# A change to a kernel

A Trainium2 kernel in Tile for eight cores. Each change is traced through the code before it is run; then its result is given, and at the end why.

## The inputs

From the reference program:

~~~python
kernel_name = 'mk_seq_preln_d2_jaxref_r4_9938b0'
~~~

The reference program's inputs, by name, type and shape, before any split over the cores:

~~~text
L0_attn_x: bfloat16 [4, 1024, 256]
L0_attn_W_qkv: bfloat16 [256, 768]
L0_attn_W_out: bfloat16 [256, 256]
L0_ffn_gate_w: bfloat16 [256, 8]
L0_ffn_gate_b: bfloat16 [8]
L0_ffn_rw1: bfloat16 [8, 256, 512]
L0_ffn_rb1: bfloat16 [8, 512]
L0_ffn_rw2: bfloat16 [8, 256, 512]
L0_ffn_rb2: bfloat16 [8, 512]
L0_ffn_rw3: bfloat16 [8, 512, 256]
L0_ffn_rb3: bfloat16 [8, 256]
L0_ffn_sw1: bfloat16 [2, 256, 512]
L0_ffn_sb1: bfloat16 [2, 512]
L0_ffn_sw2: bfloat16 [2, 256, 512]
L0_ffn_sb2: bfloat16 [2, 512]
L0_ffn_sw3: bfloat16 [2, 512, 256]
L0_ffn_sb3: bfloat16 [2, 256]
L1_attn_wq: bfloat16 [256, 256]
L1_attn_bq: bfloat16 [256]
L1_attn_wk: bfloat16 [256, 256]
L1_attn_bk: bfloat16 [256]
L1_attn_wv: bfloat16 [256, 256]
L1_attn_bv: bfloat16 [256]
L1_attn_wo: bfloat16 [256, 256]
L1_attn_bo: bfloat16 [256]
L1_attn_gamma: bfloat16 [256]
L1_attn_beta: bfloat16 [256]
L1_ffn_gate_w: bfloat16 [256, 8]
L1_ffn_experts: bfloat16 [8, 256, 256]
~~~

## The kernel

This version passes the check below. Parts that the changes do not touch are left out, as marked.

~~~python
import numpy as np
import ml_dtypes
import concourse.bass as bass
import concourse.tile as tile
from concourse import mybir
F32 = mybir.dt.float32
BF = mybir.dt.bfloat16
F16 = mybir.dt.float16
I32 = mybir.dt.int32
ALU = mybir.AluOpType
ACT = mybir.ActivationFunctionType
AX = mybir.AxisListType
P = 128
D = 256
NT = 4
RLMAX = 1e20
NB = 2
def input_shard_spec():
    return {}
def _tables():
    k = np.arange(64)[:, None]
    q = np.arange(128)[None, :]
    rel = q - k
    m = np.where((rel >= 0) & (rel <= 63), 0.0, -30000.0).astype(np.float32)
    m = np.concatenate([m, m], 0)
    mm = np.stack([m, m], 1)
    halo = np.stack([mm if c % 2 == 1 else np.stack([np.full_like(m, -30000.0), m], 1) for c in range(8)])
    m = mm
    sel = np.zeros((24, 8, 128), np.float32)
    for r in range(24):
        sel[r, r % 8, :] = 1.0
    iota8 = np.tile(np.arange(1, 9, dtype=np.float32)[None], (128, 1))
    c = np.arange(192)[None, :]
    p = np.arange(128)[:, None]
    sm = np.where((c > p) & (c <= p + 64), 0.0, -1e30).astype(np.float32)
    smh = np.stack([sm if r % 2 == 1 else np.where(c < 64, -1e30, sm) for r in range(8)]).astype(np.float32)
    return m, halo, sel, iota8, sm, smh
def kernel(tc, ins, outs):
    nc = tc.nc
    out = outs[0][:, :, :]
    ins = {k: v[tuple([slice(None)] * len(v.shape))] for k, v in ins.items()}
    bf = ml_dtypes.bfloat16
    m_np, halo_np, sel_np, iota_np, sm_np, smh_np = _tables()
    d_mask = nc.inline_tensor(m_np.reshape(128, 256).astype(bf), name="tbl_mask")
    d_halo = nc.inline_tensor(halo_np.reshape(8 * 128, 256).astype(bf), name="tbl_halo")
    d_sel = nc.inline_tensor(sel_np.reshape(24, 1024).astype(bf), name="tbl_sel")
    d_sm = nc.inline_tensor(sm_np.astype(bf), name="tbl_sm")
    d_smh = nc.inline_tensor(smh_np.reshape(8 * 128, 192).astype(bf), name="tbl_smh")
    d_iota = nc.inline_tensor(iota_np, name="tbl_iota")
    d_id16 = nc.inline_tensor(np.eye(128, dtype=np.float16), name="tbl_id16")
    d_idbf = nc.inline_tensor(np.eye(128, dtype=np.float32).astype(bf), name="tbl_idbf")
    pid = nc.partition_id()
    pinned = set()
    class InOrder:
        def __init__(self, name):
            self._name = name
        def __getattr__(self, op):
            call = getattr(getattr(nc, self._name), op)
            def issue(*args, **kw):
                r = call(*args, **kw)
                if self._name in pinned:
                    tc.keep_in_program_order(r)
                return r
            return issue
    te, ve, ae = InOrder("tensor"), InOrder("vector"), InOrder("scalar")
    xflat = ins["L0_attn_x"].rearrange("b s d -> (b s) d")
    with (
        tc.sbuf_pool(name="const", bufs=1) as cp,
        tc.sbuf_pool(name="act", bufs=1) as ap_,
        tc.sbuf_pool(name="work", bufs=3) as wp,
    ):
        cur = {}
        def ps_tile(tag, cols, name, dtype=F32):
            pool, spec = cur["p"]
            n, width = spec[tag]
            return pool.tile([P, width * (2 if dtype in (BF, F16) else 1)], dtype, tag=tag, bufs=n, name=name)
        def big(name="big", dtype=F32):
            return ps_tile("S", 0, name, dtype)
        def fp(name="f", dtype=F32, cols=512):
            return ps_tile("F" if "F" in cur["p"][1] else "H", cols, name, dtype)
        def yp(name="y", dtype=F32, cols=512):
            return ps_tile("y", cols, name, dtype) if "y" in cur["p"][1] else fp(name, dtype)
        def ctxp(name="ctx", dtype=F32, cols=512):
            return ps_tile("ctx" if "ctx" in cur["p"][1] else "S", cols, name, dtype)
        def hp(name):
            return ps_tile("H", 0, name) if "H" in cur["p"][1] else big(name)
        LAY0 = {"S": (3, 1024), "F": (1, 512), "y": (1, 512)}
        LAY1 = {"S": (2, 1024), "ctx": (1, 512), "H": (3, 512)}
        LAY3 = {"S": (2, 1536), "F": (1, 512), "ctx": (1, 512)}
        LAY2 = {"S": (2, 1024), "F": (2, 512), "y": (1, 512), "c": (1, 512)}
        x0 = ap_.tile([P, NT, D], BF, name="x0")
        xh = ap_.tile([64, D], BF, name="xh")
        wqkv = cp.tile([P, 2, 768], BF, name="wqkv")
        id16 = cp.tile([P, P], F16, name="id16")
        idbf = cp.tile([P, P], BF, name="idbf")
        mask = cp.tile([P, 2, P], BF, name="mask")
        hmask = cp.tile([P, 2, P], BF, name="hmask")
        wout = cp.tile([P, 2, D], BF, name="wout")
        nc.scalar.dma_start(out=wqkv[:], in_=ins["L0_attn_W_qkv"].rearrange("(k p) n -> p k n", p=P))
        nc.sync.dma_start(out=x0[:], in_=xflat[bass.ds(pid * 512, 512), :].rearrange("(t p) d -> p t d", p=P))
        nc.sync.dma_start(out=xh[:], in_=xflat[bass.ds((pid // 2) * 1024 + 448, 64), :])
# ... lines 102 to 106 left out
        gw0 = cp.tile([P, 2, 8], BF, name="gw0")
        nc.sync.dma_start(out=gw0[:], in_=ins["L0_ffn_gate_w"].rearrange("(k p) n -> p k n", p=P))
        gb0 = cp.tile([P, 8], BF, name="gb0")
        nc.sync.dma_start(out=gb0[:], in_=ins["L0_ffn_gate_b"].unsqueeze(0).broadcast_to([P, 8]))
        brow = cp.tile([80, P], BF, name="brow")
# ... lines 112 to 116 left out
        for e in range(10):
            w12 = cp.tile([P, 2, 2, 512], BF, tag=f"w12_{e}", name=f"w12_{e}")
            W1.append(w12[:, 0])
            W2.append(w12[:, 1])
            W3.append(cp.tile([P, 4, D], BF, name=f"w3_{e}"))
        order = [8, 9] + list(range(8))
        b3 = cp.tile([10, D], BF, name="b3")
        for n_, e in enumerate(order):
            s, i = ("s", e - 8) if e >= 8 else ("r", e)
            nc.sync.dma_start(out=W1[e], in_=ins[f"L0_ffn_{s}w1"][i].rearrange("(k p) n -> p k n", p=P))
# ... lines 127 to 132 left out
        for n in ("wq", "wk", "wv", "wo"):
            wl1[n] = cp.tile([P, 2, D], BF, name=f"l1{n}")
            nc.sync.dma_start(out=wl1[n][:], in_=ins[f"L1_attn_{n}"].rearrange("(k p) n -> p k n", p=P))
        def bcast_row(name, key):
            t = cp.tile([P, D], BF, name=name)
            nc.sync.dma_start(out=t[:], in_=ins[key].unsqueeze(0).broadcast_to([P, D]))
            return t
# ... lines 140 to 142 left out
        bvt = cp.tile([P, P], BF, name="bvt")
# ... lines 144 to 147 left out
        gw1 = cp.tile([P, 2, 8], BF, name="gw1")
        nc.sync.dma_start(out=gw1[:], in_=ins["L1_ffn_gate_w"].rearrange("(k p) n -> p k n", p=P))
        wex = cp.tile([P, 2, 8, D], BF, name="wex")
        for k in range(2):
            nc.sync.dma_start(out=wex[:, k], in_=ins["L1_ffn_experts"][:, k * 128:(k + 1) * 128, :].rearrange("e p n -> p e n"))
        sel = cp.tile([24, 8, P], BF, name="sel")
        nc.sync.dma_start(out=sel[:], in_=d_sel[:, :].rearrange("a (b c) -> a b c", b=8))
        iota8 = cp.tile([P, 8], F32, name="iota8")
        nc.sync.dma_start(out=iota8[:], in_=d_iota[:, :])
        mhalf = cp.tile([P, 1], F32, name="mhalf")
        nc.gpsimd.memset(mhalf[:], -0.5)
        ebase = cp.tile([P, 1, 1], F32, name="ebase")
        nc.gpsimd.memset(ebase[:], float(np.e))
        onesb = cp.tile([P, 1], BF, name="onesb")
        nc.gpsimd.memset(onesb[:], 1.0)
        def issue_after(inst, ref):
            tc.add_manual_dep(inst.ins, ref.ins.name,
                              mybir.DependencyInfo(mybir.DependencyClass.NoSync, mybir.DependencyReason.DATA), reason="issue order")
        def ln_stats(src, n=P, after=None):
            st = wp.tile([P, 6], F32, tag="bnst", name="bnst")
            i_ = ve.bn_stats(out=st[:n], in_=src)
            if after is not None:
                issue_after(i_, after)
            mv = wp.tile([P, 2], F32, tag="mv", bufs=6, name="mv")
            ve.bn_aggr(out=mv[:n], in_=st[:n])
            rs2 = wp.tile([P, 1], F32, tag="rs2", bufs=6, name="rs2")
            ve.tensor_scalar(out=mv[:n, 1:2], in0=mv[:n, 1:2], scalar1=1e-5, scalar2=None, op0=ALU.add)
            nc.gpsimd.tensor_tensor(out=rs2[:n], in0=mv[:n, 1:2], in1=mhalf[:n], op=ALU.pow)
            return mv, rs2
        def ln(dst, src, n=P):
            mv, rs = ln_stats(src, n)
            ve.tensor_scalar(out=dst, in0=src, scalar1=mv[:n, 0:1], scalar2=rs[:n, 0:1],
                                    op0=ALU.subtract, op1=ALU.mult)
        def transp2(dst, src, n=P, eng=None, tile_=None):
            ps = (tile_ or fp)("tp", F16, 1024)
            for k in range(2):
                te.transpose(out=ps[:, k * 128:k * 128 + n], in_=src[:, k * 128:(k + 1) * 128], identity=id16[:n, :n])
            v = ps[:, 0:256].rearrange("p (k t) -> p k t", k=2)[:, :, 0:n]
            (eng or ve.tensor_copy)(out=dst, in_=v)
        wqp = cp.tile([P, 2, 2, 16, 32], BF, name="wqp")
        ve.memset(wqp[:].rearrange("p a b c d -> p (a b c d)").bitcast(mybir.dt.uint32), 0)
        QT = ap_.tile([P, 4, 640], F16, name="QT")
        KT = ap_.tile([P, 4, 576], F16, name="KT")
        ve.memset(QT[:, :, 0:64], 0.0)
        ve.memset(QT[:, :, 576:640], 0.0)
        Vb = ap_.tile([P, 9, 8, 34], F16, name="Vb")
# ... lines 194 to 196 left out
        x1 = ap_.tile([P, NT, D], F32, name="x1")
        def pad_wq():
            for k in range(2):
                for j in range(2):
                    ve.tensor_copy(
                        out=wqp[:, j, k, :, 0:16],
                        in_=wqkv[:, k, j * 256:(j + 1) * 256].rearrange("p (h d) -> p h d", d=16))
        rla = ap_.tile([P, 2, 64], F32, name="rla")
# ... lines 205 to 207 left out
        wgt = ap_.tile([P, NT, 10], F32, name="wgt")
        w16 = ap_.tile([P, NT, 10], F16, name="w16")
        nc.gpsimd.memset(wgt[:, :, 8:10], 0.5)
        nc.gpsimd.memset(w16[:, :, 8:10], 0.5)
        wT = ap_.tile([10, 512], F16, name="wT")
        zT = ap_.tile([P, 2, 576], F16, name="zT")
        z2T = ap_.tile([P, 2, 512], F16, name="z2T")
        oT = ap_.tile([P, 2, 512], F16, name="oT")
        bias = cp.tile([P, 80], F32, name="bias")
        def b1col(e, m):
            i = e * 4 + m if e < 8 else 64 + (e - 8) * 4 + m
            return bias[:, i:i + 1]
        biash = cp.tile([P, 80], F32, name="biash")
        def b1h(e, m):
            i = e * 4 + m if e < 8 else 64 + (e - 8) * 4 + m
            return biash[:, i:i + 1]
        def b2col(e, m):
            i = 32 + e * 4 + m if e < 8 else 72 + (e - 8) * 4 + m
            return bias[:, i:i + 1]
        def l0_proj(pad):
# ... lines 228 to 231 left out
            for (a, n, t), (mv, rs) in zip(srcs, st):
                z = wp.tile([P, D], F16, tag="z", name="z")
# ... lines 234 to 265 left out
        PT = {}
        def l0_scores(kp):
            nkb = 2 if kp < 4 else 1
            for ab in range(2):
# ... lines 270 to 272 left out
                for g2 in range(2):
                    te.matmul(psv[:, g2, 0:nkb], lhsT=idbf[:], rhs=mk[:, 0:nkb].unsqueeze(2).broadcast_to([P, nkb, 2, P]),
                                     start=True, stop=False, skip_group_check=True)
                for b in range(nkb):
                    kb = kp * 2 + b
                    for hh in range(4):
                        for g2 in range(2):
                            g = ab * 2 + g2
                            j = hh % 2
                            te.matmul(
                                psv[64 * j:64 * j + 64, g2, b, hh // 2, :],
                                lhsT=KT[32 * g:32 * g + 32, hh, kb * 64:kb * 64 + 64],
                                rhs=QT[32 * g:32 * g + 32, hh, kb * 64:kb * 64 + 128],
                                start=False, stop=True, skip_group_check=True)
                pt = wp.tile([P, 2, 2, 2, P], BF, tag="pt", bufs=6, name="pt")
                if nkb == 2:
# ... lines 289 to 306 left out
        def l0_pv_safe(t, cv):
            sm = wp.tile([P, 2, 192], F32, tag="sm", bufs=1, name="smask")
            smk = wp.tile([P, 192], BF, tag="smk", bufs=1, name="smk")
# ... lines 310 to 313 left out
            for hp in range(2):
                for g in range(4):
                    ps = fp("ss")[:, 0:384].rearrange("p (j c) -> p j c", j=2)
                    for j in range(2):
                        hh = 2 * hp + j
                        te.matmul(ps[:, j, :], lhsT=QT[32 * g:32 * g + 32, hh, 64 + t * 128:192 + t * 128],
                                         rhs=KT[32 * g:32 * g + 32, hh, t * 128:t * 128 + 192], start=True, stop=True)
                    ve.tensor_tensor(out=sm[:], in0=ps, in1=smk[:].unsqueeze(1).broadcast_to([P, 2, 192]), op=ALU.add)
                    mx_ = wp.tile([P, 2], F32, tag="smx", bufs=2, name="smx")
                    ve.reduce_max(out=mx_[:], in_=sm[:], axis=AX.X)
                    ve.tensor_scalar(out=mx_[:], in0=mx_[:], scalar1=-0.25, scalar2=None, op0=ALU.mult)
                    pq = wp.tile([P, 2, 192], BF, tag="pt", bufs=6, name="pq")
# ... lines 326 to 332 left out
                    pT = wp.tile([P, 3, P], BF, tag="pt", bufs=6, name="pT")
# ... lines 334 to 337 left out
        def l0_out(t, safe=False):
# ... lines 339 to 344 left out
            o = wp.tile([P, D], F16, tag="o", name="o")
# ... lines 346 to 357 left out
            z = wp.tile([P, D], F16, tag="z", name="z")
# ... lines 359 to 363 left out
        def ffn_gate():
            lg = wp.tile([P, NT, 8], F32, tag="lg", bufs=1, name="lg")
            top = wp.tile([P, NT, 8], F32, tag="top", bufs=1, name="top")
# ... lines 367 to 375 left out
            dl = wp.tile([P, NT, 8], F32, tag="dl", bufs=1, name="dl")
            ve.tensor_tensor(out=dl[:], in0=lg[:], in1=top[:, :, 0:1].broadcast_to([P, NT, 8]), op=ALU.subtract)
            state["gexp"] = ae.activation(out=dl[:], in_=dl[:], func=ACT.Exp)
            yield
            ssum = wp.tile([P, NT], F32, tag="ssum", bufs=1, name="ssum")
# ... lines 381 to 385 left out
            ve.tensor_copy(out=w16[:, :, 0:8], in_=wgt[:, :, 0:8])
            ve.tensor_scalar(out=wgt[:, 2:4, NB:8], in0=wgt[:, 2:4, NB:8], scalar1=0.5, scalar2=None, op0=ALU.mult)
            ps = yp("wT", F16, 1024)
            for t in range(NT):
# ... lines 390 to 392 left out
            for hf in range(2):
                ps = (yp if hf else fp)("b3")
                for t in range(2):
                    tt = hf * 2 + t
                    te.matmul(ps[:, t * 256:(t + 1) * 256], lhsT=wT[:, tt * 128:(tt + 1) * 128], rhs=b3[:], start=True, stop=True)
                xv = x1[:, 2 * hf:2 * hf + 2, :].rearrange("p t d -> p (t d)")
                ve.tensor_tensor(out=xv, in0=xv, in1=ps[:], op=ALU.add)
            yield
        def ffn_down(e, hs, n, t0):
            ps = (yp if t0 else fp)("y")
            for t in range(n):
                for m in range(4):
                    te.matmul(ps[:, t * 256:(t + 1) * 256], lhsT=hs[m][:, t0 * 128 + t * 128:t0 * 128 + (t + 1) * 128],
                                     rhs=W3[e][:, m, :], start=(m == 0), stop=(m == 3))
            return ps
        def ffn_add(e, ps, n, tt0):
            for t in range(n):
                tt = tt0 + t
                ve.scalar_tensor_tensor(out=x1[:, tt, :], in0=ps[:, t * 256:(t + 1) * 256],
                                               scalar=wgt[:, tt, e:e + 1], in1=x1[:, tt, :], op0=ALU.mult, op1=ALU.add)
        def ffn_part(experts, c0, w, silu=True, gate=None, mid=None):
            prev = None
            n = w // 256
            late = []
            def finish(e, m, ps, s, h):
                if not silu:
                    th = s
                    ve.tensor_scalar(out=th[:], in0=th[:], scalar1=1.0, scalar2=None, op0=ALU.add)
                    s = wp.tile([P, w], F32, tag="silu", bufs=3, name="s")
                    ve.scalar_tensor_tensor(out=s[:], in0=ps[:, 0:w], scalar=b1col(e, m), in1=th[:],
                                                   op0=ALU.add, op1=ALU.mult)
                ve.scalar_tensor_tensor(out=h[:], in0=ps[:, w:2 * w], scalar=b2col(e, m), in1=s[:],
                                               op0=ALU.add, op1=ALU.mult)
            for e in experts:
                hs = []
                for m in range(4):
                    ps = big("h") if w == 512 or (silu and m % 2) else hp("h")
                    for j, W in enumerate((W1[e], W2[e])):
                        for k in range(2):
                            te.matmul(ps[:, j * w:(j + 1) * w], lhsT=W[:, k, m * 128:(m + 1) * 128],
                                             rhs=z2T[:, k, c0:c0 + w], start=(k == 0), stop=(k == 1))
                    down = prev is not None and m in ((1, 2) if silu else (2, 3))
                    if down:
                        t0 = n * (m - (1 if silu else 2))
                        yps = ffn_down(*prev, n, t0) if not silu else None
                    if not silu:
                        yield
                    h = wp.tile([P, w], BF, tag="glu", bufs=8, name="h")
                    hs.append(h)
                    if silu:
                        s = wp.tile([P, w], BF, tag="silu", bufs=3, name="s")
                        i_ = ae.activation(out=s[:], in_=ps[:, 0:w], func=ACT.Silu, bias=b1col(e, m))
                        if gate is not None and prev is None and m == 0:
                            issue_after(i_, state["gexp"])
                        finish(e, m, ps, s, h)
                        if down:
                            yps = ffn_down(*prev, n, t0)
                    else:
                        s = wp.tile([P, w], F32, tag="tanh", bufs=3, name="th")
                        ae.activation(out=s[:], in_=ps[:, 0:w], func=ACT.Tanh, bias=b1h(e, m), scale=0.5)
                        late.append((e, m, ps, s, h))
                        if len(late) > 1:
                            finish(*late.pop(0))
                    if down:
                        ffn_add(prev[0], yps, n, c0 // 128 + t0)
                    if gate is not None and m == 3:
                        next(gate, None)
                    if not (e == experts[-1] and m == 3):
                        yield
                prev = (e, hs)
            for x in late:
                finish(*x)
            for i in range(2):
                ffn_add(prev[0], ffn_down(*prev, n, n * i), n, c0 // 128 + n * i)
                if mid is not None:
                    mid(c0 // 128 + i)
            yield
        bqk = cp.tile([P, 2, 16], BF, name="bqk")
        w1p = cp.tile([P, 2, 2, 16, 32], BF, name="w1p")
        xnb = ap_.tile([P, NT, D], F32, name="xnb")
        z3T = ap_.tile([P, 2, 512], F16, name="z3T")
        c1T = ap_.tile([P, 2, 512], F16, name="c1T")
        z4T = ap_.tile([P, 2, 512], F16, name="z4T")
        x3 = x1
        QL = [ap_.tile([P, 8, 2, 64], F16, name=f"Q1_{i}") for i in range(2)]
        KL = [ap_.tile([P, 8, 2, 64], F16, name=f"K1_{i}") for i in range(2)]
        VL = [ap_.tile([P, 4, 8, 17], F16, name=f"V1_{i}") for i in range(2)]
        CN = {}
        zs = {}
        state = {}
        Y = [ap_.tile([P, 8, D], F16, name=f"Y{t}") for t in range(2)]
        def l1_qk(hf, ih, j):
            dst = (QL if j == 0 else KL)[hf]
            ps = big("qk1") if state.get("first") else fp("qk1")
            for c2 in range(2):
                for i in range(4):
                    for k in range(2):
                        for g in range(4):
                            te.matmul(
                                ps[32 * g:32 * g + 32, (i * 2 + c2) * 64:(i * 2 + c2 + 1) * 64],
                                lhsT=w1p[:, j, k, c2 * 8 + ih * 4 + i, :],
                                rhs=z3T[:, k, hf * 256 + g * 64:hf * 256 + (g + 1) * 64],
                                start=(k == 0), stop=(k == 1), tile_position=(0, 32 * g))
                if c2 == 0:
                    yield
            state["ev"] = ve.tensor_tensor(
                out=dst[:, ih * 4:ih * 4 + 4],
                in0=ps[:, 0:512].rearrange("p (i c t) -> p i c t", i=4, c=2),
                in1=bqk[:, j].rearrange("p (c i) -> p i c", c=2)[:, ih * 4:ih * 4 + 4].unsqueeze(3).broadcast_to([P, 4, 2, 64]),
                op=ALU.add)
            yield
        def l1_v(hf):
            ps = fp("v1")
            for hq in range(4):
                h = hf * 4 + hq
                for c2 in range(2):
                    for k in range(2):
                        te.matmul(ps[64 * c2:64 * c2 + 64, hq * 128:(hq + 1) * 128],
                                         lhsT=z3T[:, k, h * 64:(h + 1) * 64], rhs=wl1["wv"][:, k, c2 * 128:(c2 + 1) * 128],
                                         start=(k == 0), stop=(k == 1))
            for hq in range(4):
                ve.tensor_tensor(
                    out=VL[hf][:, hq, :, 0:16],
                    in0=ps[:, hq * 128:(hq + 1) * 128].rearrange("p (i d) -> p i d", i=8),
                    in1=bvt[:].rearrange("p (i d) -> p i d", i=8), op=ALU.add)
            yield
        def l1_ln(t):
            mv, rs = ln_stats(x1[:, t, :])
            z = wp.tile([P, D], F16, tag="z", name="z")
            ve.tensor_scalar(out=z[:], in0=x1[:, t, :], scalar1=mv[:, 0:1], scalar2=rs[:, 0:1],
                                    op0=ALU.subtract, op1=ALU.mult)
            zs[t] = (z, mv, rs)
        def l1_pre(hf, wait=0):
            for _ in range(wait):
                yield
            for t in (2 * hf, 2 * hf + 1):
                transp2(z3T[:, :, t * 128:(t + 1) * 128], zs[t][0], tile_=(lambda *a: big(a[0], F16)) if state.get("first") else None,
                        eng=ae.copy if state.get("first") else None)
                yield
            yield from l1_qk(hf, 0, 0)
            yield from l1_qk(hf, 0, 1)
            state["s", hf] = True
            yield
            for t in (2 * hf, 2 * hf + 1):
                _, mv, rs = zs[t]
                i_ = ve.tensor_scalar(out=xnb[:, t, :], in0=x1[:, t, :], scalar1=mv[:, 0:1], scalar2=rs[:, 0:1],
                                             op0=ALU.subtract, op1=ALU.mult)
                issue_after(i_, state["ev"])
                nc.gpsimd.tensor_tensor(out=xnb[:, t, :], in0=xnb[:, t, :], in1=bo[:], op=ALU.add)
                nc.gpsimd.tensor_tensor(out=x1[:, t, :], in0=x1[:, t, :], in1=beta[:], op=ALU.add)
            yield from l1_v(hf)
            yield from l1_qk(hf, 1, 1)
            state["k", hf] = True
            yield from l1_qk(hf, 1, 0)
            state["q", hf] = True
        def l1_norm(hf, qh, g0, g1, cv):
            rl = rl1.rearrange("p (h t) (a i) -> p h (t a) i", h=2, a=2)[:, hf, g0:g1, qh * 4:qh * 4 + 4]
            ve.reciprocal(out=rl, in_=cv[:, g0:g1, :, 16])
            ve.tensor_tensor(out=CN[hf][:, g0:g1, qh * 4:qh * 4 + 4, :], in0=cv[:, g0:g1, :, 0:16],
                                    in1=rl.unsqueeze(3).broadcast_to([P, g1 - g0, 4, 16]), op=ALU.mult)
        def new_cn(hf):
            CN[hf] = wp.tile([P, 4, 8, 16], F16, tag="cn", bufs=2, name="cn")
        def l1_attn(hf, bg, main=None, rate=1.0):
            units = [(qh, kt, g) for qh in range(2) for kt in range(8) for g in range(4)]
            nu = 4 if main else 3
            groups = [units[i:i + nu] for i in range(0, len(units), nu)]
            ctx = {}
            acc = 0
            new_cn(hf)
            def need(key):
                while key not in state:
                    step(bg)
            def pv(grp, pt):
                for n, (qh, kt, g) in enumerate(grp):
                    first = qh not in ctx
                    if first:
                        ctx[qh] = ctxp("ctx1")[:, 0:272].rearrange("p (g i c) -> p g i c", g=4, i=4)
                    cv = ctx[qh]
                    for i in range(4):
                        te.matmul(cv[:, g, i, :], lhsT=pt[n][:, i * 128:(i + 1) * 128],
                                         rhs=VL[hf][:, g, kt, :],
                                         start=(first and i == 0), stop=(kt == 7),
                                         skip_group_check=True)
                    if kt == 7 and g == 3:
                        l1_norm(hf, qh, 0, 4, cv)
            pend = []
            for grp in groups:
                qh, kt, g = grp[-1]
                need(("s", hf))
                if kt >= 4:
                    need(("k", hf))
                if qh:
                    need(("q", hf))
                nt = 2 if nu == 4 else 3
                sp = [big("s1") for _ in range(0, len(grp), nt)]
                for n, (qh, kt, g) in enumerate(grp):
                    state["after"] = te.matmul(
                        sp[n // nt][:, n % nt * 512:(n % nt + 1) * 512],
                        lhsT=KL[hf][32 * g:32 * g + 32, kt].rearrange("p c t -> p (c t)"),
                        rhs=QL[hf][32 * g:32 * g + 32, qh * 4:qh * 4 + 4].rearrange("p i c t -> p (i c t)"),
                        start=True, stop=True)
                pts = []
                for n in range(0, len(grp), nt):
                    w = min(nt, len(grp) - n)
                    pt = wp.tile([P, 3, 512], BF, tag="pt", bufs=6, name="p1")
                    ae.activation(out=pt[:, 0:w].rearrange("p n q -> p (n q)"), in_=sp[n // nt][:, 0:w * 512], func=ACT.Exp, scale=0.25)
                    pts += [pt[:, i] for i in range(w)]
                pend.append((grp, pts))
                acc += rate
                while main and acc >= 1:
                    acc -= 1
                    step(main)
                    step(main)
                    if not main:
                        bg.append(l1_pre(1, 2))
                if len(pend) > (1 if nu == 4 else 2):
                    pv(*pend.pop(0))
                step(bg)
                if nu == 4:
                    step(bg)
            while main:
                step(main)
                if not main:
                    bg.append(l1_pre(1, 1))
            for x in pend:
                pv(*x)
        def l1_y(t, n=4, eng=ae.copy):
            for q in range(8 // n):
                ps = big("y1") if n == 4 else fp("y1")
                for e2 in range(n // 2):
                    for k in range(2):
                        i_ = te.matmul(ps[:, e2 * 512:(e2 + 1) * 512], lhsT=z4T[:, k, t * 128:(t + 1) * 128],
                                              rhs=wex[:, k, q * n + e2 * 2:q * n + e2 * 2 + 2, :].rearrange("p e n -> p (e n)"),
                                              start=(k == 0), stop=(k == 1))
                        if "after" in state:
                            issue_after(i_, state["after"])
                eng(out=Y[t][:, q * n:q * n + n, :].rearrange("p e n -> p (e n)"), in_=ps[:, 0:n * 256])
                yield
        def l1_attn_safe():
            for hf in range(2):
                new_cn(hf)
                Q1, K1, V1 = QL[hf], KL[hf], VL[hf]
                for qh in range(2):
                    cv = ctxp("ctxs")[:, 0:272].rearrange("p (g i c) -> p g i c", g=4, i=4)
                    for g, i4 in [(g, i4) for g in range(4) for i4 in range(4)]:
                        i = qh * 4 + i4
                        sp = big("ss1")
                        for n in range(2):
                            te.matmul(
                                sp[:, n * 512:(n + 1) * 512],
                                lhsT=Q1[32 * g:32 * g + 32, i].rearrange("p c t -> p (c t)"),
                                rhs=K1[32 * g:32 * g + 32, n * 4:n * 4 + 4].rearrange("p i c t -> p (i c t)"),
                                start=True, stop=True)
                        mx_ = wp.tile([P, 1], F32, tag="smx", bufs=2, name="smx1")
                        ve.reduce_max(out=mx_[:], in_=sp[:, 0:1024], axis=AX.X)
                        ve.tensor_scalar(out=mx_[:], in0=mx_[:], scalar1=-0.25, scalar2=None, op0=ALU.mult)
                        pq = wp.tile([P, 1024], BF, tag="pt", bufs=6, name="pq1")
                        ae.activation(out=pq[:], in_=sp[:, 0:1024], func=ACT.Exp, bias=mx_[:, 0:1], scale=0.25)
                        pst = fp("st1", BF)
                        for kt in range(8):
                            te.transpose(out=pst[:, kt * 128:(kt + 1) * 128], in_=pq[:, kt * 128:(kt + 1) * 128], identity=idbf[:])
                        pT = wp.tile([P, 1024], BF, tag="pt", bufs=6, name="pT1")
                        ve.tensor_copy(out=pT[:], in_=pst[:, 0:1024])
                        for kt in range(8):
                            te.matmul(cv[:, g, i4, :], lhsT=pT[:, kt * 128:(kt + 1) * 128], rhs=V1[:, g, kt, :],
                                             start=(kt == 0), stop=(kt == 7))
                    l1_norm(hf, qh, 0, 4, cv)
                for t in (2 * hf, 2 * hf + 1):
                    for _ in l1_post(t):
                        pass
            for t in range(2):
                for _ in l1_y(t):
                    pass
        def l1_post(t, eng=None):
            cn = CN[t // 2]
            yield
            ps = fp("ct", F16, 1024)
            for a in range(2):
                te.transpose(out=ps[:, a * 128:(a + 1) * 128], in_=cn[:, 2 * (t % 2) + a].rearrange("p i d -> p (i d)"), identity=id16[:])
            (eng or ve.tensor_copy)(
                out=c1T[:, :, t * 128:(t + 1) * 128].rearrange("p c (a t) -> p a c t", a=2),
                in_=ps[:, 0:256].rearrange("p (a c t) -> p a c t", a=2, c=2))
            yield
            ps2 = fp("ao1")
            for k in range(2):
                te.matmul(ps2[:, 0:D], lhsT=c1T[:, k, t * 128:(t + 1) * 128], rhs=wl1["wo"][:, k, :],
                                 start=(k == 0), stop=(k == 1))
            o1 = wp.tile([P, D], F32, tag="o1", name="o1")
            ve.tensor_tensor(out=o1[:], in0=ps2[:, 0:D], in1=xnb[:, t, :], op=ALU.add)
            mv, rs = ln_stats(o1[:])
            ve.scalar_tensor_tensor(out=o1[:], in0=o1[:], scalar=mv[:, 0:1], in1=gamma[:], op0=ALU.subtract, op1=ALU.mult)
            ve.scalar_tensor_tensor(out=x3[:, t, :], in0=o1[:], scalar=rs[:, 0:1], in1=x3[:, t, :], op0=ALU.mult, op1=ALU.add)
            yield
            z = wp.tile([P, D], F16, tag="z", name="z")
            ln(z[:], x3[:, t, :])
            yield
            yield
            yield
            transp2(z4T[:, :, t * 128:(t + 1) * 128], z, eng=eng)
            yield
        def step(q):
            while q:
                try:
                    next(q[0])
                    return
                except StopIteration:
                    q.pop(0)
        def both(a, b):
            while True:
                n = next(a, 1), next(b, 1)
                if n == (1, 1):
                    return
                yield
        okt = ap_.tile([P, 2, 64], F32, name="okt")
        okc = ap_.tile([P, 1], F32, name="okc")
        ones1 = ap_.tile([P, 1], F32, name="ones1")
        nc.gpsimd.memset(ones1[:], 1.0)
        oki = ap_.tile([1, 1], I32, name="oki")
        osum = ap_.tile([1, 1], F32, name="osum")
        kown = ap_.tile([P, 33], F32, name="kown")
        nc.gpsimd.memset(kown[:, 32:33], 0.0)
        def flag_check():
            ve.tensor_scalar(out=okt[:], in0=rla[:], scalar1=1e-30, scalar2=None, op0=ALU.is_ge)
            ve.scalar_tensor_tensor(out=okt[:], in0=rla[:], scalar=RLMAX, in1=okt[:], op0=ALU.is_le, op1=ALU.mult,
                                           accum_out=okc[:])
            fps = fp("okps")
            te.matmul(fps[0:1, 0:1], lhsT=ones1[:], rhs=okc[:], start=True, stop=True)
            ve.tensor_scalar(out=kown[0:1, 32:33], in0=fps[0:1, 0:1], scalar1=16384.0, scalar2=None, op0=ALU.is_equal)
        def run_main():
            with tc.psum_pool(name="psA", bufs=1) as pp:
                cur["p"] = (pp, LAY1)
                l0_proj(True)
                l0_scores(0)
                l0_scores(1)
                bps = yp("bps", BF, 1024)
                te.transpose(out=bps[:, 0:80], in_=brow[:], identity=idbf[:80, :80])
                ve.tensor_copy(out=bias[:], in_=bps[:, 0:80])
                ve.tensor_scalar(out=biash[:], in0=bps[:, 0:80], scalar1=0.5, scalar2=None, op0=ALU.mult)
                gens = []
                for t in range(NT):
                    for g in gens:
                        next(g, None)
                    gens.append(l0_out(t))
                    next(gens[-1])
                    if t < 3:
                        l0_scores(t + 2)
                for _ in range(5):
                    for g in gens:
                        next(g, None)
                gate = ffn_gate()
                next(gate)
                nc.gpsimd.memset(bqk[:], 0.0)
                for j, n in enumerate(("bq", "bk")):
                    for g in range(4):
                        nc.sync.dma_start(
                            out=bqk[32 * g:32 * g + 16, j, :],
                            in_=ins[f"L1_attn_{n}"].rearrange("(c d) -> d c", d=16))
                nc.gpsimd.memset(w1p[:], 0.0)
                for j, n in enumerate(("wq", "wk")):
                    for k in range(2):
                        nc.gpsimd.tensor_copy(
                            out=w1p[:, j, k, :, 0:16],
                            in_=wl1[n][:, k, :].rearrange("p (h d) -> p h d", d=16))
                for hf in range(2):
                    nc.gpsimd.memset(VL[hf][:, :, :, 16:17], 1.0)
                for _ in ffn_part(order[:2 + NB], 0, 512, gate=gate):
                    pass
                for _ in ffn_part(order[2 + NB:], 0, 256, mid=l1_ln):
                    pass
                fb = ffn_part(order[2 + NB:], 256, 256, silu=False, mid=l1_ln)
                for _ in range(3):
                    next(fb)
                pinned.update(("tensor", "scalar"))
                state["first"] = True
                g0 = l1_pre(0)
                while ("s", 0) not in state:
                    next(g0)
                    next(fb)
                state.pop("first")
                bg = [g0]
                l1_attn(0, bg, [fb], 1.5)
                while ("s", 1) not in state:
                    step(bg)
            with tc.psum_pool(name="psB2", bufs=1) as pp:
                cur["p"] = (pp, LAY3)
                bg.extend([both(l1_post(0), l1_post(1)), l1_y(0, 2, ve.tensor_copy)])
                l1_attn(1, bg)
                pinned.clear()
                while bg:
                    step(bg)
                state.pop("after", None)
                last = [[l1_post(2, ae.copy)], [l1_post(3, ae.copy)]]
                for n in range(3):
                    for q in last:
                        step(q)
                    if n == 0:
                        flag_check()
                last.append([l1_y(1)])
                while any(last):
                    for q in last:
                        step(q)
        def run_safe():
            state.pop("after", None)
            ve.memset(kown[0:1, 32:33], 1.0)
            for e in range(9):
                w12 = cp.tile([P, 2, 2, 512], BF, tag=f"w12_{e}", name=f"w12b_{e}")
                W1[e], W2[e] = w12[:, 0], w12[:, 1]
                s, i = ("s", e - 8) if e >= 8 else ("r", e)
                nc.sync.dma_start(out=W1[e], in_=ins[f"L0_ffn_{s}w1"][i].rearrange("(k p) n -> p k n", p=P))
                nc.sync.dma_start(out=W2[e], in_=ins[f"L0_ffn_{s}w2"][i].rearrange("(k p) n -> p k n", p=P))
            with tc.psum_pool(name="psC", bufs=1) as pp:
                cur["p"] = (pp, LAY0)
                l0_proj(False)
                for t in range(NT):
                    for _ in l0_out(t, True):
                        pass
                gate = ffn_gate()
                next(gate)
                for g in (ffn_part(order[:2 + NB], 0, 512, gate=gate), ffn_part(order[2 + NB:], 0, 256),
                          ffn_part(order[2 + NB:], 256, 256, silu=False)):
                    for _ in g:
                        pass
                for hf in range(2):
                    for t in range(2):
                        l1_ln(2 * hf + t)
                    for _ in l1_pre(hf):
                        pass
                l1_attn_safe()
        memo = {}
        def at(shape, dt, name):
            if name not in memo:
                memo[name] = ap_.tile(shape, dt, name=name)
            return memo[name]
        def tail():
            with tc.psum_pool(name="psD", bufs=1) as pp:
                cur["p"] = (pp, LAY2)
                tail_body()
        def tail_body():
            ps = yp("gate1")
            for t in range(NT):
                for k in range(2):
                    te.matmul(ps[:, t * 8:t * 8 + 8], lhsT=z4T[:, k, t * 128:(t + 1) * 128], rhs=gw1[:, k, :],
                                     start=(k == 0), stop=(k == 1))
            ve.tensor_scalar(out=kown[:, 0:32], in0=ps[:, 0:32], scalar1=1e-6, scalar2=None, op0=ALU.max)
            every = at([P, 8, 33], F32, "every")
            with tc.collective(replica_groups=[list(range(8))], shared_outs=[every[:]], sems=1) as cc:
                (recv,) = cc.sems
                cc.remote_dma_broadcast_einops(every[:], kown[:], remote_sem=recv, repeat="R p f -> S p R f")
                cc.wait_inc(recv, 16, acquire=[every[:]])
            for t in (2, 3):
                Y[t:] = []
                Y.append(cp.tile([P, 8, D], F16, tag=f"w12_{t + 5}", name=f"Y{t}"))
            ybg = [l1_y(2, 2), l1_y(3, 2)]
            ka = at([P, 8, 8], F32, "ka")
            ve.tensor_copy(out=ka[:].rearrange("p (h t) e -> p h (t e)", h=2),
                                  in_=every[:, bass.ds((pid // 2) * 2, 2), 0:32])
            kb_ = at([P, 8, 8], BF, "kbf")
            ve.tensor_copy(out=kb_[:], in_=ka[:])
            r = at([P, 8], F32, "rsc")
            rb = at([P, 8], BF, "rbf")
            nc.gpsimd.memset(rb[:], 1.0)
            kc = at([P, 8, 8], F32, "kc")
            for it in range(8):
                ps = yp("cs")
                for s in range(8):
                    state["after"] = te.matmul(ps[:, 0:8], lhsT=rb[:, s:s + 1].broadcast_to([P, P]), rhs=kb_[:, s, :], start=(s == 0), stop=(s == 7))
                step(ybg)
                c = wp.tile([P, 8], F32, tag="cs", name="cs")
                ve.reciprocal(out=c[:], in_=ps[:, 0:8])
                ve.tensor_tensor(out=kc[:], in0=ka[:], in1=c[:].unsqueeze(1).broadcast_to([P, 8, 8]), op=ALU.mult)
                rsum = wp.tile([P, 8], F32, tag="rsum", name="rsum")
                ve.reduce_sum(out=rsum[:], in_=kc[:], axis=AX.X)
                with nc.allow_low_precision(reason="bf16 matmul operand"):
                    ve.reciprocal(out=(r if it == 7 else rb)[:], in_=rsum[:])
            while ybg:
                step(ybg)
            sc = at([P, 8, 8], F32, "sc")
# ... lines 870 to 888 left out
            ownt = [cp.tile([P, 2, 512], F32, tag=f"w12_{i + 4}", name=f"own{i}") for i in range(3)]
            own = [ownt[e // 2][:, e % 2, :] for e in range(6)]
            for e in range(5):
                ps = fp("ob")
                te.matmul(ps[:, 0:512], lhsT=sel[:, e, :], rhs=sTo[:], start=True, stop=True)
                ae.copy(out=own[e], in_=ps[:, 0:512])
                if e == 1:
                    ae.copy(out=sT[:], in_=pst[0:24, 0:1024])
            cnt = ps_tile("c", 0, "cnt")[:, 0:20].rearrange("p (e t) -> p e t", e=5)
            first = True
            for e in range(5):
                for j in range(8):
                    cm = wp.tile([P, 512], BF, tag="cmp", bufs=4, name="cm")
                    ve.tensor_scalar(out=cm[:], in0=own[e], scalar1=sc[:, j, e:e + 1], scalar2=None, op0=ALU.is_lt)
                    for t in range(NT):
                        te.matmul(cnt[:, e, t:t + 1], lhsT=cm[:, t * 128:(t + 1) * 128], rhs=onesb[:],
                                         start=first, stop=(j == 7), skip_group_check=True)
                        first = False
            for e in (5, 6, 7):
                ps = big("bc")
                for hf in range(2):
                    te.matmul(ps[:, hf * 512:(hf + 1) * 512], lhsT=sel[:, e, :], rhs=sT[:, hf * 512:(hf + 1) * 512], start=True, stop=True)
                for t in range(NT):
                    jk = wp.tile([P, 1024], BF, tag="pt", bufs=6, name="jka")
# ... lines 913 to 928 left out
            allo = [cp.tile([P, 8, D], BF, tag=f"w12_{t}", name=f"allo{t}") for t in range(NT)]
            of = out.rearrange("b s d -> (b s) d").rearrange("(r t p) d -> p t r d", r=8, t=NT)
            with tc.collective(replica_groups=[list(range(8))], shared_outs=[a[:] for a in allo], sems=NT) as cc:
                recv = cc.sems
                for t in range(NT):
                    ps = fp("fin")
                    for e in range(8):
                        dg = wp.tile([P, P], F16, tag="dg", bufs=16, name="dg")
# ... lines 937 to 954 left out
~~~

## The check

Each version is built for the chip and then run in the instruction-level simulator with its race detector on. The run must end, and the outputs must be finite and agree with the reference within bounds. A version can fail by a data race, a semaphore race, a deadlock, NaN or inf, wrong values, a read of memory that it has not written, or a refusal by the build. The simulator fills memory that was never written with NaN and refuses most reads of bytes that still belong to an earlier tile. Tile gives a tile its slot at its first write; tiles of one tag take their slots in the order in which the code first writes them, while other ready work may be reordered; a deadlock over slots is found when the kernel is built.

## Change 1, to the kernel above

~~~diff
--- before.py
+++ after.py
@@ -14,7 +14,7 @@
 D = 256
 NT = 4
 RLMAX = 1e20
-NB = 2
+NB = 3
 def input_shard_spec():
     return {}
 def _tables():
@@ -510,11 +510,14 @@
                         te.matmul(ps[64 * c2:64 * c2 + 64, hq * 128:(hq + 1) * 128],
                                          lhsT=z3T[:, k, h * 64:(h + 1) * 64], rhs=wl1["wv"][:, k, c2 * 128:(c2 + 1) * 128],
                                          start=(k == 0), stop=(k == 1))
+                if hq == 1:
+                    yield
             for hq in range(4):
                 ve.tensor_tensor(
                     out=VL[hf][:, hq, :, 0:16],
                     in0=ps[:, hq * 128:(hq + 1) * 128].rearrange("p (i d) -> p i d", i=8),
                     in1=bvt[:].rearrange("p (i d) -> p i d", i=8), op=ALU.add)
+            state["v", hf] = True
             yield
         def l1_ln(t):
             mv, rs = ln_stats(x1[:, t, :])
@@ -552,17 +555,17 @@
                                     in1=rl.unsqueeze(3).broadcast_to([P, g1 - g0, 4, 16]), op=ALU.mult)
         def new_cn(hf):
             CN[hf] = wp.tile([P, 4, 8, 16], F16, tag="cn", bufs=2, name="cn")
-        def l1_attn(hf, bg, main=None, rate=1.0):
+        def l1_attn(hf, bg, main=None, rate=()):
             units = [(qh, kt, g) for qh in range(2) for kt in range(8) for g in range(4)]
             nu = 4 if main else 3
             groups = [units[i:i + nu] for i in range(0, len(units), nu)]
             ctx = {}
-            acc = 0
             new_cn(hf)
             def need(key):
                 while key not in state:
                     step(bg)
             def pv(grp, pt):
+                need(("v", hf))
                 for n, (qh, kt, g) in enumerate(grp):
                     first = qh not in ctx
                     if first:
@@ -576,7 +579,7 @@
                     if kt == 7 and g == 3:
                         l1_norm(hf, qh, 0, 4, cv)
             pend = []
-            for grp in groups:
+            for n_grp, grp in enumerate(groups):
                 qh, kt, g = grp[-1]
                 need(("s", hf))
                 if kt >= 4:
@@ -598,22 +601,20 @@
                     ae.activation(out=pt[:, 0:w].rearrange("p n q -> p (n q)"), in_=sp[n // nt][:, 0:w * 512], func=ACT.Exp, scale=0.25)
                     pts += [pt[:, i] for i in range(w)]
                 pend.append((grp, pts))
-                acc += rate
-                while main and acc >= 1:
-                    acc -= 1
+                for _ in range(rate[n_grp % len(rate)] if main else 0):
                     step(main)
                     step(main)
                     if not main:
-                        bg.append(l1_pre(1, 2))
+                        bg.append(l1_pre(1, 3))
                 if len(pend) > (1 if nu == 4 else 2):
                     pv(*pend.pop(0))
                 step(bg)
-                if nu == 4:
+                if nu == 4 and not main:
                     step(bg)
             while main:
                 step(main)
                 if not main:
-                    bg.append(l1_pre(1, 1))
+                    bg.append(l1_pre(1, 0))
             for x in pend:
                 pv(*x)
         def l1_y(t, n=4, eng=ae.copy):
@@ -760,17 +761,20 @@
                 for _ in ffn_part(order[2 + NB:], 0, 256, mid=l1_ln):
                     pass
                 fb = ffn_part(order[2 + NB:], 256, 256, silu=False, mid=l1_ln)
-                for _ in range(3):
+                for _ in range(5):
                     next(fb)
                 pinned.update(("tensor", "scalar"))
                 state["first"] = True
                 g0 = l1_pre(0)
+                n = 0
                 while ("s", 0) not in state:
                     next(g0)
-                    next(fb)
+                    if n in (1, 4, 5):
+                        next(fb)
+                    n += 1
                 state.pop("first")
                 bg = [g0]
-                l1_attn(0, bg, [fb], 1.5)
+                l1_attn(0, bg, [fb], (1, 1, 1, 2, 1, 2, 1, 2, 1, 2, 2, 1, 2, 1, 2, 1))
                 while ("s", 1) not in state:
                     step(bg)
             with tc.psum_pool(name="psB2", bufs=1) as pp:
~~~

### Trace

1. The hunks, in the diff's order.
 - `NB = 3`: the silu list becomes `order[:5]` = 8, 9, 0, 1, 2 and the split list `order[5:]` = 3 to 7. It also moves the `wgt[:, 2:4, NB:8]` slice.
 - `l1_v`: a yield after `hq == 1` with the `fp("v1")` PSUM tile open, then `state["v", hf] = True`.
 - `l1_attn`: `rate` becomes a tuple, `acc` goes, and `pv` begins with `need(("v", hf))`.
 - The main loop: a `for` over a count fixed at entry, `l1_pre(1, 3)`, a second `step(bg)` only once main is empty, and `l1_pre(1, 0)`.
 - `run_main`: five `next(fb)`, later ones only at n in (1, 4, 5), and a 16-entry rate.

2. NB and the values. The tanh path forms (x+b)(1+tanh((x+b)/2)), twice the silu. It runs only for `order[2 + NB:]` at c0 = 256, which is tiles 2 and 3 of experts 3 to 7. The scaling by 0.5 covers `wgt[:, 2:4, 3:8]`, exactly those. Expert 2 now goes through Silu at w = 512 for all four tiles and keeps full weight there. `w16` is copied before the scaling, so the b3 term is untouched. The safe path slices by the same NB. The gate gets five `next(gate, None)` calls rather than four; the default absorbs an extra one. The values agree.

3. Is `l1_pre(1)` appended twice? The count is now taken once as `range(rate[...] if main else 0)`. If main empties in the first of two trips, the second trip finds `not main` and appends again. So the count matters. `fb` yields twice per m: 5 × 4 × 2 = 40, less one for the last m, plus the final yield, giving 40. The 41st `next` raises StopIteration.
 Consumed beforehand: five, plus those of the `("s", 0)` loop. `l1_pre(0)` gives n=0 and 1 for the transposes, 2 and 3 for the first qk, 4 and 5 for the second, and 6 sets `s`. Trips 1, 4 and 5 step `fb`: three. Total 8, leaving 32 yields.
 Each rate trip steps twice, so 16 trips use them and the 17th empties main. Cumulative rates are 1, 2, 3, 5, 6, 8, 9, 11, 12, 14, 16, 17. The 17th trip is at group 11, whose rate is 1. One append only; later groups see an empty main and take 0. For `l1_attn(1, bg)` main is None, so the conditional never evaluates the modulo by `len(())`.

4. Do `need` loops end? A missing key with an empty `bg` would spin for ever. `g0` resumes after `s`: step 1 runs to the v middle, 2 ends v, 3 and 4 are qk, 5 sets `k`, 6 ends the last qk, 7 sets `q` and pops. Group 0 takes step 1. Group 1 has `len(pend)` = 2, so `pv` calls `need` and takes step 2, then the ordinary step 3. Groups 2 to 5 take 4 to 7. `k` is needed at group 4 and was set in group 3; `q` is needed at group 8 and was set in group 5. So every VL write is issued before the first `pv` that reads it.
 For hf = 1, `bg[0]` is the rest of `l1_pre(1)`, and `v`, `k` and `q` come from stepping it. The loops end.

5. Does a PSUM tile of `psA` stay open when that pool closes? After the append, groups 11 to 15 give two bg steps each, ten in all. `l1_pre(1, 3)` spends them on three waits, two transposes, four qk yields and the yield after `state["s", 1] = True`. The generator then rests exactly where no PSUM tile is held, and the `("s", 1)` loop takes no trip. An eleventh step would have left v1 half written in `psA`, but the final `pv` calls find `("v", 0)` set and do not step. `zs[2]` and `zs[3]` come from `mid` before the 40th yield, at group 10, ahead of the first read at group 12. Closed by the count.

6. Can the held v1 tile exhaust tag H (3 slots in LAY1)? At group 0's end v1 takes one slot, and `late` holds the h of expert 4, m0. Group 1 has rate 1 and runs m1: h(m1) takes the third slot. `down` is true only at m 2 and 3, so no y tile is wanted before v1 finishes in the same group. Full slots without a way out do not arise there.
 With qk open at group 2, m2 does want y: qk, h(m1) and h(m2) fill the tag. Is that a cycle? y's matmuls wait for h(m1). Its tanh is earlier on the in-order scalar stream, and `finish` of m1 is on Vector, which is not in `pinned`. That `finish` needs neither y nor any later matmul, only the `tanh`, `silu` and `glu` tiles. It can be scheduled, frees a slot, and y proceeds.
 Group 3 runs m3 and the next m0 before qk(1,0) opens; group 4 runs only m1 during it. No cycle.

7. In `psB2`, tag F has one slot. l1_v holds it across its yield, but `bg[0]` is stepped alone until it ends, and attention uses S and ctx. `l1_post` and `l1_y` sit behind it in the list. No second F tile comes in between.

8. v1's accumulation across the yield: each (hq, c2) group is complete, k=0 with start and k=1 with stop, before the yield. The Trainium skill's PSUM page says a starting matmul clears written bits over the bank and the touched quadrants, and no data. Columns 0:256 are finished and never accumulated again, so the clears by hq 2 and 3 cost nothing. Matmuls in between write other tiles, and two live tiles do not share a bank. The Vector adds still read after all four hq, an order Tile derives from the tile accesses.

9. Slots in the first phase: five `next(fb)` leave h(m1) and h(m2) in H with one spare. `l1_pre(0)` works in S through `big`, and `fb` with w = 256 and silu off never asks for S. Step n=1 finishes m1, and n=4 takes m3's slot. No conflict. The name `n` reset to 0 in `run_main` is not read across its other loops. `pt` holds at most two groups of two tiles, under 6.

10. Parts of `l0_out`, `ffn_gate` and the tail are left out; the change reaches them only through NB, which the printed scaling line covers. The riskiest new access is the double append at a rate of 2, closed by the 17th trip falling on the single trip of group 11; next is the v1 tile over the pool change, closed by the ten-step count. No fault was found, so the forecast is that the version passes.

Verdict before the run: it passes the check (chance of passing: 89 in 100).

### Result

The version passed the check.

## Why change 1 passed

A near version read memory that it had not written, or went out of bounds:

~~~text
concourse.bass_interp.WorkerFailure: Worker process crashed during simulation: 1 (exit code 1), 2 (exit code 1), 3 (exit code 1), 4 (exit code 1), 5 (exit code 1), 6 (exit code 1), 7 (exit code 1), 8 (exit code 1)
Worker 1 raised RuntimeError: Attempt to read data for sbuf tensor V1_0_252 (id: 77) accessed memory that's partially uninitialized
(The other workers' errors are in this exception's `raised`, and on stderr.)
~~~

From that version to this one:

~~~diff
--- before.py
+++ after.py
@@ -518,4 +518,5 @@
                     in0=ps[:, hq * 128:(hq + 1) * 128].rearrange("p (i d) -> p i d", i=8),
                     in1=bvt[:].rearrange("p (i d) -> p i d", i=8), op=ALU.add)
+            state["v", hf] = True
             yield
         def l1_ln(t):
@@ -565,4 +566,5 @@
                     step(bg)
             def pv(grp, pt):
+                need(("v", hf))
                 for n, (qh, kt, g) in enumerate(grp):
                     first = qh not in ctx
~~~

The fragile place is the first `pv` of `l1_attn(0, ...)`. The change splits `l1_v` with a yield after `hq == 1` and takes away the second `step(bg)` while `main` is not empty. Group 0 therefore gives `g0` one step, which ends halfway through the v1 matmuls, before any Vector add into `VL[0]`. In group 1 `len(pend)` is 2, and `pv` reads `VL[hf][:, g, kt, :]` ahead of that group's `step(bg)`.

`need(("v", hf))` steps `bg` until `state["v", hf] = True`, which stands after the four adds. The adds are thus issued before the reading matmuls, and Tile orders the read behind them.

The near version lacks those two lines. Its message names `V1_0_252`, the tile `VL[0]`, as "partially uninitialized": only column 16 had been written, by `nc.gpsimd.memset(VL[hf][:, :, :, 16:17], 1.0)`. The message names no instruction, but the printed code reads `VL` only in `pv` and in `l1_attn_safe`, and the safe path runs `l1_pre` to its end for both halves before `l1_attn_safe`; so the reader is `pv`.

The deciding rule comes from the code and the message: Tile orders accesses by the order in which the code issues them, so a read issued before its writer does not wait for that writer; here `pv` could wait only for the earlier memset of column 16. In the kernel before the change, `l1_v` had no inner yield and group 0 took two steps, so the adds came first.

On a chip. No chip run of this version is shown, and a pass in the simulator leaves that open.

The trace in hindsight. The forecast was right. Step 4 decided it: one step in group 0 reaches the v middle, and `need` takes the second before `pv` reads. The near run confirms exactly that risk. Recounted: 40 yields of `fb`, 8 consumed, 17th trip at group 11, ten later `bg` steps. Step 10 ranked the double append and the v1 tile over the pool change first and left out the `need` line, the one the near version shows to be decisive. The pass settles for this build the slot question of step 6, which relied on Vector work being reordered. No step rested on left-out lines beyond the NB reach noted in step 10.

To carry over. When a producer generator gains a yield or is stepped less often, count its steps up to the first consumer's read, and check that a key set after its last write is awaited at that read.
